# A change to a kernel

A Trainium2 kernel in raw Bass. Each change is traced through the code before it is run; then its result is given, and at the end why.

## The kernel

This version passes the check below. Parts that the changes do not touch are left out, as marked.

~~~python
from contextlib import ExitStack
import concourse.bass as bass
from concourse import mybir
ALU = mybir.AluOpType
ACT = mybir.ActivationFunctionType
F32 = mybir.dt.float32
F16 = mybir.dt.float16
I32 = mybir.dt.int32
P = 128
H = P // 2
CH = 512
NC = 4
LEAKY = 0.0003
# ... lines 14 to 17 left out
B_SCORE, B_GR, B_GU = B_R, B_R, B_Z
B_PAIR = (B_XH, B_A2)
# ... lines 20 to 24 left out
B_SHIFT = B_XH
# ... lines 26 to 36 left out
PACK_ATT, N_ATT = columns([("W1b", P), ("W1c", P), ("W1a_W1d_W2", 2 * P + H), ("w3", 1),
                           ("b1", 1), ("b2", 1), ("b3", 1)])
PACK_REST, N_REST = columns([("gated", 6 * P), ("b_gated", 3), ("gamma", 2), ("beta", 2), ("mean", 2), ("var", 2),
                             ("D1", 4 * P), ("D2", 2 * P), ("F", 1), ("b_d1", 2), ("b_d2", 1), ("b_f", 1)])
def rec_kernel(nc, xs, pack_gru, pack_state, pack_att, pack_rest, out):
    T = xs.shape[0] - 1
# ... lines 43 to 62 stand in the diff
        return low % NC == TILED % NC and has(low - TILED)
# ... lines 64 to 81 stand in the diff
        def sem(name):
            return ctx.enter_context(nc.semaphore(name))
        p_gru = sb("p_gru", [P, N_GRU])
        p_state = sb("p_state", [P, N_STATE])
        p_att = sb("p_att", [P, N_ATT])
        p_rest = sb("p_rest", [P, N_REST])
        w_hi = sb("w_hi", [P, NW, P], F16)
# ... lines 89 to 95 stand in the diff
        b_zr = sb("b_zr", [P, 2])
        b_keep = sb("b_keep", [P, 1])
        bn_t = sb("bn_t", [P, 6, 2])
        x32 = sb("x32", [P, NC, CH])
        x_hi = sb("x_hi", [P, NC, CH], F16)
        x_lo = sb("x_lo", [P, NC, CH], F16)
        h32 = sb("h32", [P, NC, CH])
        h_hi = sb("h_hi", [P, HIST, CH], F16)
        h_lo = sb("h_lo", [P, HIST, CH], F16)
        g32 = sb("g32", [P, NC, CH])
        g_hi = sb("g_hi", [P, NC, CH], F16)
        g_lo = sb("g_lo", [P, NC, CH], F16)
        news = sb("news", [P, NC, CH])
        w_d1 = sb("w_d1", [P, 4 * P])
# ... lines 110 to 116 stand in the diff
        d = sb("d", [P, 2, CH])
        hn = sb("hn", [P, 2, CH])
        hn_hi = sb("hn_hi", [P, NC, CH], F16)
# ... lines 120 to 134 stand in the diff
        y2p, y2 = hn, news
        y = c_news[:, 0, :]
        ps = ctx.enter_context(nc.psum_tensor("ps", [P, 8, CH], F32))
# ... lines 138 to 142 left out
        gru_landed, input_landed, state_landed = sem("gru_landed"), sem("input_landed"), sem("state_landed")
        att_landed, rest_landed = sem("att_landed"), sem("rest_landed")
        news_landed = [sem(f"news_landed{c}") for c in range(NC)]
        x_landed = [sem(f"x_landed{c}") for c in range(NC)]
        zeroed, warm = sem("zeroed"), sem("warm")
        prep = sem("prep")
        b_ready = sem("b_ready")
        reset_half, reset_split = sem("reset_half"), sem("reset_split")
        input_half, input_split = sem("input_half"), sem("input_split")
        state_half, state_split = sem("state_half"), sem("state_split")
        att_half, att_split = sem("att_half"), sem("att_split")
        gated_half, gated_split = sem("gated_half"), sem("gated_split")
        bn_ready = sem("bn_ready")
        news_pe, c_ready = sem("news_pe"), sem("c_ready")
        xhi_ready, xlo_ready = sem("xhi_ready"), sem("xlo_ready")
        r_pe, hh_pe, z_pe, xh_pe = sem("r_pe"), sem("hh_pe"), sem("z_pe"), sem("xh_pe")
        r_ready, z_ready, hc_ready = sem("r_ready"), sem("z_ready"), sem("hc_ready")
        t1_ready, t2_ready = sem("t1_ready"), sem("t2_ready")
        d_ready, e_ready, h_ready = sem("d_ready"), sem("e_ready"), sem("h_ready")
        d_early = sem("d_early")
        hhi_ready, hlo_ready = sem("hhi_ready"), sem("hlo_ready")
        hn_ready, hnhi_ready, hnlo_ready = sem("hn_ready"), sem("hnhi_ready"), sem("hnlo_ready")
        a1_pe, a1p_ready, a1hi_ready, a1lo_ready = sem("a1_pe"), sem("a1p_ready"), sem("a1hi_ready"), sem("a1lo_ready")
        a2_pe, a2p_ready = [sem(f"a2_pe{p}") for p in range(2)], [sem(f"a2p_ready{p}") for p in range(2)]
        a2hi_ready, a2lo_ready = [sem(f"a2hi_ready{p}") for p in range(2)], [sem(f"a2lo_ready{p}") for p in range(2)]
        score_pe, s_ready = sem("score_pe"), sem("s_ready")
        rows_stored, score_landed = sem("rows_stored"), sem("score_landed")
        gr_pe, ghh_pe, gxh_pe, gu_pe = sem("gr_pe"), sem("ghh_pe"), sem("gxh_pe"), sem("gu_pe")
        gr_ready, gu_ready, gc_ready = sem("gr_ready"), sem("gu_ready"), sem("gc_ready")
        gt1_ready, gt2_ready, gus_ready = sem("gt1_ready"), sem("gt2_ready"), sem("gus_ready")
        gd_ready, ge_ready, g_ready = sem("gd_ready"), sem("ge_ready"), sem("g_ready")
        ghi_ready, glo_ready = sem("ghi_ready"), sem("glo_ready")
        newshi_ready, newslo_ready = sem("newshi_ready"), sem("newslo_ready")
        d1_scaled, d1_half, d1_split = sem("d1_scaled"), sem("d1_half"), sem("d1_split")
        shift_pe, b1_ready = sem("shift_pe"), sem("b1_ready")
        d1_pe, y1p_ready, y1_ready = sem("d1_pe"), sem("y1p_ready"), sem("y1_ready")
        d2_pe, y2p_ready, y2_ready = sem("d2_pe"), sem("y2p_ready"), sem("y2_ready")
        f_pe, y_ready, y_stored = sem("f_pe"), sem("y_ready"), sem("y_stored")
        block = ctx.enter_context(nc.Block())
        @block.sync
        def _(sp):
            def load_x(step, c):
                return sp.dma_start(x32[:, c, :], xs[step, :, c * CH:(c + 1) * CH])
            def load_news(c):
                sp.dma_start(news[:, c, :], xs[T, :, c * CH:(c + 1) * CH]).then_inc(news_landed[c], 16)
            first = PACK_GRU["b"].stop
            sp.dma_start(p_gru[:, 0:first], pack_gru[:, 0:first]).then_inc(gru_landed, 16)
            sp.dma_start(p_gru[:, first:], pack_gru[:, first:]).then_inc(input_landed, 16)
            load_x(0, 1).then_inc(x_landed[1], 16)
            load_x(0, 2).then_inc(x_landed[2], 16)
            load_x(0, 3).then_inc(x_landed[3], 16)
            sp.dma_start(p_state[:, :], pack_state).then_inc(state_landed, 16)
            sp.dma_start(p_att[:, :], pack_att).then_inc(att_landed, 16)
            load_news(0)
            load_news(1)
# ... lines 198 to 210 stand in the diff
            load_step(1, 1)
            load_news(3)
            load_step(1, 2)
            load_step(1, 3)
            sp.dma_start(p_rest[:, :], pack_rest).then_inc(rest_landed, 16)
            for c in range(NC):
# ... lines 217 to 240 stand in the diff
        @block.gpsimd
        def _(pool):
            g = nc.gpsimd
            g.memset(hn_hi[:, 0, :], 0.0).then_inc(warm, 1)
            g.memset(ones[:, :], 1.0).then_inc(zeroed, 1)
            g.memset(g32[:, :, :], 0.0).then_inc(zeroed, 1)
            def state_news(item, count):
                c, k = item % NC, item % 2
                if isinstance(item, int) and item < NC:
                    pool.wait_ge(news_landed[c], 16)
                pool.wait_ge(h_ready, count)
                g.tensor_tensor(hn[:, k, :], h32[:, c, :], news[:, c, :], ALU.mult).then_inc(hn_ready, 1)
            def state_news_low(item, count):
                k = item % 2
                pool.wait_ge(hnhi_ready, count)
                g.tensor_tensor(hn_lo[:, item % NC, :], hn[:, k, :], hn_hi[:, item % NC, :], ALU.subtract).then_inc(hnlo_ready, 1)
            def state_low(item, count):
                c = item % NC
                pool.wait_ge(hhi_ready, count)
                g.tensor_tensor(h_lo[:, item % HIST, :], h32[:, c, :], h_hi[:, item % HIST, :], ALU.subtract).then_inc(hlo_ready, 1)
            def input_low(item, count):
                c = item % NC
                pool.wait_ge(xhi_ready, count)
                g.tensor_tensor(x_lo[:, c, :], x32[:, c, :], x_hi[:, c, :], ALU.subtract).then_inc(xlo_ready, 1)
            def split_state():
# ... lines 266 to 270 left out
                g.tensor_tensor(lo, p_state[:, :], hi, ALU.subtract).then_inc(state_split, 1)
            def early(low):
                if low + 2 >= NC + 2:
                    if low == NC:
                        pool.wait_ge(xlo_ready, NC + 2)
                    input_low(low + 2, low + 3)
                if has(low - LAG - 1):
                    gated_share(low - LAG - 1, low - LAG, 4 * NC)
                if has(low - 1):
# ... lines 280 to 289 stand in the diff
            split_state()
            def slot(s0, off):
                low = off + (s0 if isinstance(s0, int) else LOOP_LO)
                def at(lag):
                    return s0 + (off - lag + 1)
                def landed(lag):
                    return 4 * (s0 + (off - lag - (low - lag) % NC)) + 16
                if has(low - LAG - 4) and has(low - LAG - 4 + NC):
                    c = (low - LAG - 4) % NC
                    pool.wait_ge(ghi_ready, at(LAG + 4))
                    g.tensor_tensor(g_lo[:, c, :], g32[:, c, :], g_hi[:, c, :], ALU.subtract).then_inc(glo_ready, 1)
                if has(low - 1):
                    state_news(low - 1, at(1))
                if has(low - LAG - 1):
# ... lines 304 to 310 stand in the diff
                if has(low):
                    c, k = low % NC, low % 2
                    pool.wait_ge(hc_ready, at(0))
                    g.tensor_tensor(d[:, k, :], h32[:, c, :], hc[:, k, :], ALU.subtract).then_inc(d_ready, EARLY + 1 if low == EARLY else 1)
# ... lines 315 to 318 left out
            for s in range(EARLY, LOOP_LO):
                slot(s - s % NC, s % NC)
            with pool.Fori(LOOP_LO, LOOP_HI, HIST) as s0:
                for off in range(HIST):
                    slot(s0, off)
            for s in range(LOOP_HI, ITEMS):
                slot(s - s % NC, s % NC)
            def gated_low(item):
                c = item % NC
                pool.wait_ge(ghi_ready, item + 1)
                g.tensor_tensor(g_lo[:, c, :], g32[:, c, :], g_hi[:, c, :], ALU.subtract).then_inc(glo_ready, 1)
            def late(low):
                item = low - LAG
                if low == ITEMS:
                    gated_low(item - 4)
                if low == ITEMS:
# ... lines 335 to 341 stand in the diff
                    gated_low(item - 3)
                elif low <= SHORT + 1:
                    gated_low(item - 3 if low <= SHORT else item - 2)
                if SHORT <= low < LAST - 1:
                    gated_low(item - 2 if low == SHORT else item - 1)
                if ITEMS <= low < ITEMS + NC:
                    c = low - ITEMS
                    pool.wait_ge(newshi_ready, c + 1)
                    g.tensor_tensor(news_lo[:, c, :], news[:, c, :], news_hi[:, c, :], ALU.subtract).then_inc(newslo_ready, 1)
                if low == ITEMS + NC:
                    pool.wait_ge(d1_half, 1)
                    g.tensor_tensor(d1_lo, w_d1[:, :], d1_hi, ALU.subtract).then_inc(d1_split, 1)
# ... lines 354 to 356 left out
        def _(act):
            a = nc.scalar
            a.dma_start(x32[:, 0, :], xs[0, :, 0:CH]).then_inc(x_landed[0], 16)
            act.wait_ge(zeroed, 1)
            a.activation(spare[:, :], ones[:, 0:1], ACT.Sigmoid)
            def reset_first(c):
                act.wait_ge(r_pe, c + 1)
                a.activation(r[:, c % 2, :], ps[:, B_R0[c % 2], :], ACT.Sigmoid, bias=b_zr[:, 1:2]).then_inc(r_ready, 1)
            def candidate_first(c):
                act.wait_ge(t2_ready, c + 1)
                a.activation(hc[:, c % 2, :], t[:, c % 2, :], ACT.Tanh, bias=b_h).then_inc(hc_ready, 1)
            def update_first(c):
                act.wait_ge(z_pe, c + 1)
                a.activation(ps[:, B_Z0[c], :], ps[:, B_Z0[c], :], ACT.Sigmoid, bias=b_keep[:, 0:1],
                             scale=-1.0).then_inc(z_ready, 1)
            def state_high(item, count):
                act.wait_ge(h_ready, count)
                a.activation(h_hi[:, item % HIST, :], h32[:, item % NC, :], ACT.Copy).then_inc(hhi_ready, 1)
            def state_news_high(item, count):
                act.wait_ge(hn_ready, count)
                a.activation(hn_hi[:, item % NC, :], hn[:, item % 2, :], ACT.Copy).then_inc(hnhi_ready, 1)
# ... lines 378 to 380 left out
            def news_part(c):
                act.wait_ge(news_pe, c + 1)
                a.activation(c_news[:, c, :], ps[:, B_NEWS[c], :], ACT.Identity,
                             bias=p_att[:, PACK_ATT["b1"]]).then_inc(c_ready, 1)
            def input_high(item, landed, freed):
# ... lines 386 to 389 left out
                a.activation(x_hi[:, c, :], x32[:, c, :], ACT.Copy).then_inc(xhi_ready, 2 if isinstance(item, int) and item == 1 else 1)
# ... lines 391 to 394 left out
            def split_gated_high(k):
                act.wait_ge(rest_landed, 16)
                hi = w_hi[:, GW_U + 3 * k:GW_U + 3 * k + 3, :].rearrange("p k m -> p (k m)")
                a.activation(hi, p_rest[:, PACK_REST["gated"]][:, 3 * k * P:(3 * k + 3) * P], ACT.Copy).then_inc(gated_half, 1)
# ... lines 399 to 426 left out
            relu_1_high(0, 1)
            second_high(2)
            def relu_2(p, count):
# ... lines 430 to 450 stand in the diff
                act.wait_ge(r_pe, low + 1)
                a.activation(r[:, low % 2, :], ps[:, B_R, :], ACT.Sigmoid, bias=b_zr[:, 1:2]).then_inc(r_ready, 1)
# ... lines 453 to 459 stand in the diff
                if low == NC:
                    news_part(3)
                    relu_1_high(1, 2)
# ... lines 463 to 469 stand in the diff
                act.wait_ge(z_pe, low + 1)
                a.activation(ps[:, B_Z, :], ps[:, B_Z, :], ACT.Sigmoid, bias=b_zr[:, 0:1]).then_inc(z_ready, 1)
                if low == NC:
                    state_news_high(3, 4)
                    relu_1_high(2, 3)
                if has(low - LAG - 3):
                    act.wait_ge(g_ready, low - LAG - 2)
                    a.activation(g_hi[:, (low - LAG - 3) % NC, :], g32[:, (low - LAG - 3) % NC, :], ACT.Copy).then_inc(ghi_ready, 1)
# ... lines 478 to 482 left out
            def slot(s0, off):
                low = off + (s0 if isinstance(s0, int) else LOOP_LO)
                def at(lag):
                    return s0 + (off - lag + 1)
# ... lines 487 to 496 stand in the diff
                        a.activation(ps[:, B_GXH, :], ps[:, B_GXH, :], ACT.Tanh, bias=b_gated[:, 2:3]).then_inc(gc_ready, 1)
                    else:
                        act.wait_ge(gt2_ready, late(LAG + 1))
                        a.activation(ps[:, B_GXH, :], gt[:, (low - LAG - 1) % 2, :], ACT.Tanh, bias=b_gated[:, 2:3]).then_inc(gc_ready, 1)
                if has(low - 1):
# ... lines 502 to 508 stand in the diff
                if has(low - 2):
                    relu_1_high(low - 2, at(2))
                if has(low - 1):
                    state_news_high(low - 1, at(1))
                if has(low - LAG):
                    act.wait_ge(gu_pe, at(LAG))
                    a.activation(gu[:, (low - LAG) % 2, :], ps[:, B_GU, :], ACT.Sigmoid, bias=b_gated[:, 0:1]).then_inc(gu_ready, 1)
                if has(low + 3):
                    input_high(low + 3, 4 * (s0 + (off + 3 - (low + 3) % NC)) + 16, at(1))
                if has(low):
                    k = low % 2
                    act.wait_ge(t2_ready, at(0))
                    a.activation(hc[:, k, :], t[:, k, :], ACT.Tanh, bias=b_h).then_inc(hc_ready, 1)
                if has(low - LAG - 3) and has(low - LAG - 3 + NC):
                    c = (low - LAG - 3) % NC
                    act.wait_ge(g_ready, at(LAG + 3))
                    a.activation(g_hi[:, c, :], g32[:, c, :], ACT.Copy).then_inc(ghi_ready, 1)
                if has(low - LAG):
                    act.wait_ge(gr_pe, late(LAG))
                    a.activation(gr[:, (low - LAG) % 2, :], ps[:, B_GR, :], ACT.Sigmoid, bias=b_gated[:, 1:2]).then_inc(gr_ready, 1)
                if has(low):
                    act.wait_ge(z_pe, at(0))
                    a.activation(ps[:, B_Z, :], ps[:, B_Z, :], ACT.Sigmoid, bias=b_zr[:, 0:1]).then_inc(z_ready, 1)
            for s in range(NC, EARLY):
                early(s)
            for s in range(EARLY, LOOP_LO):
                slot(s - s % NC, s % NC)
            with act.Fori(LOOP_LO, LOOP_HI, HIST) as s0:
                for off in range(HIST):
                    slot(s0, off)
            b_f = p_rest[:, PACK_REST["b_f"]]
            for s in range(LOOP_HI, ITEMS):
                slot(s - s % NC, s % NC)
            def head_1(c):
                for k in range(2):
# ... lines 544 to 546 left out
                    a.activation(y1p[c % 2][:, k, :], ps[:, B_D1[c][k], :], ACT.Identity,
                                 bias=b_leak[:, k:k + 1], scale=LEAKY).then_inc(y1p_ready, 1)
            def head_2(c):
                act.wait_ge(d2_pe, c + 1)
                a.activation(y2p[:, c % 2, :], ps[:, B_D2[c % 2], :], ACT.Identity,
                             bias=b_leak[:, 2:3], scale=LEAKY).then_inc(y2p_ready, 1)
            def head_out():
                act.wait_ge(f_pe, 1)
                a.activation(y[:, :], ps[:, B_F, :], ACT.Sigmoid, bias=b_f).then_inc(y_ready, 1)
            def gated_high(item):
                act.wait_ge(g_ready, item + 1)
                a.activation(g_hi[:, item % NC, :], g32[:, item % NC, :], ACT.Copy).then_inc(ghi_ready, 1)
# ... lines 559 to 575 stand in the diff
                    state_news_high(ITEMS - 1, ITEMS)
                if has(item):
                    act.wait_ge(gu_pe, item + 1)
                    act.wait_ge(gus_ready, item - 1)
                    a.activation(gu[:, item % 2, :], ps[:, B_GU, :], ACT.Sigmoid, bias=b_gated[:, 0:1]).then_inc(gu_ready, 1)
# ... lines 581 to 586 left out
                if has(item):
                    act.wait_ge(gr_pe, item - NC + 1)
                    a.activation(gr[:, item % 2, :], ps[:, B_GR, :], ACT.Sigmoid, bias=b_gated[:, 1:2]).then_inc(gr_ready, 1)
                if SHORT <= low < LAST - 1:
                    gated_high(item - 1)
                if ITEMS <= low < ITEMS + NC:
# ... lines 593 to 595 left out
                    a.activation(news_hi[:, c, :], news[:, c, :], ACT.Copy).then_inc(newshi_ready, 1)
                if low == ITEMS + NC:
                    act.wait_ge(d1_scaled, 2)
                    a.activation(d1_hi, w_d1[:, :], ACT.Copy).then_inc(d1_half, 1)
# ... lines 600 to 611 left out
        def _(dve):
            v = nc.vector
            def split(lo, src, half, ready):
# ... lines 615 to 617 left out
                v.tensor_copy(hi_part, src).then_inc(half, 1)
                dve.wait_ge(half, 1)
                v.tensor_tensor(lo_part, src, hi_part, ALU.subtract).then_inc(ready, 1)
            def split_gated_low(k):
# ... lines 622 to 624 left out
                v.tensor_tensor(lo, p_rest[:, PACK_REST["gated"]][:, 3 * k * P:(3 * k + 3) * P], hi, ALU.subtract).then_inc(gated_split, 1)
            att_cols = 2 * P + H
            att_w = p_att[:, PACK_ATT["W1a_W1d_W2"]]
            att_hi = w_hi[:, A_HS:A_HS + 3, :].rearrange("p k m -> p (k m)")[:, 0:att_cols]
            att_lo = w_lo[:, A_HS:A_HS + 3, :].rearrange("p k m -> p (k m)")[:, 0:att_cols]
            def prepare_att_1():
                w1a, w1b, w1c = att_w[:, 0:P], p_att[:, PACK_ATT["W1b"]], p_att[:, PACK_ATT["W1c"]]
                dve.wait_ge(att_landed, 16)
                v.tensor_tensor(w1_news[:, :], w1b, w1c, ALU.add).then_inc(prep, 1)
                v.tensor_tensor(w1a, w1a, w1b, ALU.subtract).then_inc(prep, 1)
            def split_att_high():
                dve.wait_ge(prep, 2)
                v.tensor_copy(att_hi, att_w).then_inc(att_half, 1)
            def split_att_low():
                dve.wait_ge(att_half, 1)
                v.tensor_tensor(att_lo, att_w, att_hi, ALU.subtract).then_inc(att_split, 1)
            def prepare_att_2():
                w3 = p_att[:, PACK_ATT["w3"]]
                v.tensor_scalar(w3_col[:, 0:1], w3, 0.0, None, ALU.is_gt).then_inc(prep, 1)
                v.tensor_scalar(w3_col[:, 1:2], w3, 0.0, None, ALU.is_lt).then_inc(prep, 1)
                v.scalar_tensor_tensor(out=w3_col[:, 3:4], in0=w3, scalar=-1.0, in1=w3,
                                       op0=ALU.mult, op1=ALU.max).then_inc(prep, 1)
                v.memset(w3_pair[:, :], 0.0).then_inc(prep, 1)
                dve.wait_ge(prep, 6)
# ... lines 649 to 659 stand in the diff
            def attention_1_low(item, count):
                k = item % NC
                dve.wait_ge(a1hi_ready, count)
                v.scalar_tensor_tensor(out=a1_lo[:, k, :], in0=ps[:, att_bank(item), :], scalar=0.0,
                                       in1=a1_hi[:, k, :], op0=ALU.max, op1=ALU.subtract).then_inc(a1lo_ready, 1)
            def gated_difference(item, count):
                dve.wait_ge(gc_ready, count)
                v.tensor_tensor(ps[:, gxh_bank(item), :], ps[:, gxh_bank(item), :], g32[:, item % NC, :], ALU.subtract).then_inc(gd_ready, 1)
            def gated_step(item, count):
                dve.wait_ge(gd_ready, count)
                dve.wait_ge(gus_ready, count)
                v.tensor_tensor(ps[:, gxh_bank(item), :], ps[:, gxh_bank(item), :], gus[:, item % 2, :], ALU.mult).then_inc(ge_ready, 1)
# ... lines 672 to 681 left out
            def bn_guess():
                dve.wait_ge(bn_ready, 2)
                v.tensor_scalar(root.bitcast(I32), u.bitcast(I32), -1, RSQRT_MAGIC, ALU.mult, ALU.add).then_inc(bn_ready, 1)
            def bn_square(i):
                dve.wait_ge(bn_ready, 3 * i + 3)
                v.tensor_tensor(u, root, root, ALU.mult).then_inc(bn_ready, 1)
            def bn_error(i):
                dve.wait_ge(bn_ready, 3 * i + 4)
                v.scalar_tensor_tensor(out=u, in0=u, scalar=-0.5, in1=var, op0=ALU.mult, op1=ALU.mult).then_inc(bn_ready, 1)
            def bn_root(i):
                dve.wait_ge(bn_ready, 3 * i + 5)
                v.scalar_tensor_tensor(out=root, in0=u, scalar=1.5, in1=root, op0=ALU.add, op1=ALU.mult).then_inc(bn_ready, 1)
            def bn_scale():
                dve.wait_ge(bn_ready, 3 * NEWTON + 3)
                v.tensor_tensor(scale, root, p_rest[:, PACK_REST["gamma"]], ALU.mult).then_inc(bn_ready, 1)
            def bn_mean():
                dve.wait_ge(bn_ready, 3 * NEWTON + 4)
                v.scalar_tensor_tensor(out=u, in0=scale, scalar=-1.0, in1=p_rest[:, PACK_REST["mean"]],
                                       op0=ALU.mult, op1=ALU.mult).then_inc(bn_ready, 1)
# ... lines 701 to 704 left out
            def scale_d1(k):
                dve.wait_ge(bn_ready, 3 * NEWTON + 4)
                half = slice(2 * k * P, 2 * (k + 1) * P)
                v.tensor_scalar(w_d1[:, half], dw1[:, half], scale[:, k:k + 1], None, ALU.mult).then_inc(d1_scaled, 1)
            def shift_bias():
                dve.wait_ge(shift_pe, 1)
                v.tensor_tensor(b_d1[:, :], p_rest[:, PACK_REST["b_d1"]], ps[:, B_SHIFT, 0:2], ALU.add).then_inc(b1_ready, 1)
                v.tensor_scalar(b_leak[:, 2:3], b_d2, LEAKY, None, ALU.mult).then_inc(b1_ready, 1)
                dve.wait_ge(b1_ready, 1)
                v.tensor_scalar(b_leak[:, 0:2], b_d1[:, :], LEAKY, None, ALU.mult).then_inc(b1_ready, 1)
# ... lines 715 to 721 stand in the diff
                                       in1=r[:, k, :], op0=ALU.add, op1=ALU.mult).then_inc(t1_ready, NC + 1 if low == NC else 1)
                if has(low - LAG - 1):
                    gated_difference(low - LAG - 1, low - LAG)
                    gated_step(low - LAG - 1, low - LAG)
                    gated_state(low - LAG - 1, low - LAG)
                dve.wait_ge(c_ready, min(low - 1, NC))
# ... lines 728 to 734 stand in the diff
                attention_1_low(item, item + 1)
                dve.wait_ge(hc_ready, low + 1)
                v.tensor_tensor(d[:, k, :], h32[:, low % NC, :], ps[:, B_HC, :], ALU.subtract).then_inc(d_early, 1)
                dve.wait_ge(d_early, low - NC + 1)
                dve.wait_ge(z_ready, low + 1)
                v.tensor_tensor(d[:, k, :], d[:, k, :], ps[:, B_Z, :], ALU.mult).then_inc(e_ready, NC + 1 if low == NC else 1)
                dve.wait_ge(e_ready, low + 1)
                v.tensor_tensor(h32[:, low % NC, :], d[:, k, :], ps[:, B_HC, :], ALU.add).then_inc(h_ready, 1)
# ... lines 743 to 750 left out
            def slot(s0, off):
                low = off + (s0 if isinstance(s0, int) else LOOP_LO)
                def at(lag):
                    return s0 + (off - lag + 1)
# ... lines 755 to 767 stand in the diff
                    dve.wait_ge(r_ready, at(0))
                    v.scalar_tensor_tensor(out=t[:, k, :], in0=ps[:, B_HH, :], scalar=b_hs,
                                           in1=r[:, k, :], op0=ALU.add, op1=ALU.mult).then_inc(t1_ready, 1)
# ... lines 771 to 781 left out
                known = low if isinstance(s0, int) else None
# ... lines 783 to 786 left out
                if known == LOOP_HI:
                    bn_error(0)
                if known == LOOP_HI + 1:
                    bn_square(1)
                if known == LOOP_HI + 2:
                    bn_root(1)
                if known == LOOP_HI + 3:
                    bn_error(2)
                if has(low - LAG):
# ... lines 796 to 798 left out
                    v.tensor_tensor(gt[:, k, :], gr[:, k, :], ps[:, B_GHH, :], ALU.mult).then_inc(gt1_ready, 1)
# ... lines 800 to 803 left out
                if known == LOOP_HI:
                    bn_root(0)
                if known == LOOP_HI + 1:
                    bn_error(1)
                if known == LOOP_HI + 2:
# ... lines 809 to 843 left out
            def new_state_first(c):
                dve.wait_ge(hc_ready, c + 1)
                dve.wait_ge(z_ready, c + 1)
                v.tensor_tensor(h32[:, c, :], hc[:, c % 2, :], ps[:, B_Z0[c], :], ALU.mult).then_inc(h_ready, 1)
# ... lines 848 to 866 left out
            for s in range(EARLY, LOOP_LO):
                slot(s - s % NC, s % NC)
            with dve.Fori(LOOP_LO, LOOP_HI, HIST) as s0:
                for off in range(HIST):
                    slot(s0, off)
            for s in range(LOOP_HI, ITEMS):
# ... lines 873 to 881 left out
                v.scalar_tensor_tensor(out=y2[:, c, :], in0=ps[:, B_D2[c % 2], :], scalar=b_d2,
                                       in1=y2p[:, c % 2, :], op0=ALU.add, op1=ALU.max).then_inc(y2_ready, 1)
# ... lines 884 to 895 stand in the diff
                    attention_1_low(low - 2, low - 1)
                if low == LAST - 2:
                    head_1(0, 0)
                    head_1(0, 1)
                if has(item):
# ... lines 901 to 903 left out
                    v.tensor_tensor(gt[:, k, :], gr[:, k, :], ps[:, B_GHH, :], ALU.mult).then_inc(gt1_ready, 1)
# ... lines 905 to 932 left out
        def _(pe):
            m = nc.tensor
            def split_product(bank, w, hi, lo, start, stop):
# ... lines 936 to 949 left out
            def attention_1(item, count):
                c, k, bank = item % HIST, item % NC, att_bank(item)
                pe.wait_ge(hlo_ready, count)
                split_product(bank, A_HS, h_hi[:, c, :], h_lo[:, c, :], start=True, stop=False)
                pe.wait_ge(hnlo_ready, count)
                split_product(bank, A_HN, hn_hi[:, k, :], hn_lo[:, k, :], start=False, stop=True).then_inc(a1_pe, 1)
            def candidate_state(item, count):
                pe.wait_ge(hlo_ready, count)
                return split_product(B_HH, U_H, h_hi[:, item % HIST, :], h_lo[:, item % HIST, :], start=True, stop=True).then_inc(hh_pe, 1)
# ... lines 959 to 961 left out
            def first_item(bank, w, done):
                m.matmul(ps[:, bank, :], p_gru[:, PACK_GRU[w]], x32[:, 0, :], start=True, stop=True).then_inc(done, 1)
            pe.wait_ge(gru_landed, 16)
            pe.wait_ge(x_landed[0], 16)
# ... lines 966 to 970 left out
            for c in range(1, NC):
                x = (x_hi[:, c, :], x_lo[:, c, :])
                pe.wait_ge(xlo_ready, c + 1)
# ... lines 974 to 989 left out
            candidate_state(0, 1)
            def scores(count, bank=B_SCORE):
# ... lines 992 to 1001 stand in the diff
                    for k in range(2):
                        done = m.matmul(ps[k * H:(k + 1) * H, B_PAIR[p], :], w[:, A_2, 0:H], a1[:, 2 * p + k, :],
                                        start=w is w_hi and a1 is a1_hi, stop=a1 is a1_lo)
                done.then_inc(a2_pe[p], NC)
            def early(low):
                x = (x_hi[:, low % NC, :], x_lo[:, low % NC, :])
                h = (h_hi[:, (low - NC) % HIST, :], h_lo[:, (low - NC) % HIST, :])
                hg = (h_hi[:, (low - LAG) % HIST, :], h_lo[:, (low - LAG) % HIST, :])
# ... lines 1010 to 1017 left out
                def candidate_part():
                    pe.wait_ge(t1_ready, low + 1)
# ... lines 1020 to 1026 stand in the diff
                split_product(B_R, U_R, *h, start=False, stop=True).then_inc(r_pe, 1)
                attention_part()
                if has(low - LAG):
# ... lines 1030 to 1035 left out
                if pairs_of(low - 1):
                    pe.wait_ge(a2lo_ready[0], paired(low - 1))
                pe.wait_ge(t2_ready, low)
# ... lines 1039 to 1045 stand in the diff
                elif low == NC:
                    pe.wait_ge(h_ready, NC)
                else:
# ... lines 1049 to 1062 left out
                if low > FIRST_SCORED and score_of(low):
                    pe.wait_ge(r_ready, low + 1)
                    scores(scored(low))
                if pairs_of(low):
# ... lines 1067 to 1070 left out
                    if low == TILED:
                        pe.wait_ge(c_ready, NC)
                    else:
                        pe.wait_ge(a2lo_ready[1], paired(low - NC))
                    attention_2(1)
            def slot(s0, off):
                low = off + (s0 if isinstance(s0, int) else LOOP_LO)
                def at(lag):
                    return s0 + (off - lag + 1)
                def late(lag):
                    return s0 + (off - lag + 1 - NC)
                def parts(hi, lo, n, lag):
                    k = (low - lag) % n
# ... lines 1084 to 1183 left out
            def head_2(c):
# ... lines 1185 to 1188 left out
                bank = B_D2[c % 2]
# ... lines 1190 to 1192 left out
            def head_out():
                pe.wait_ge(y2_ready, NC)
                for c in range(NC):
                    done = m.matmul(ps[32 * c:32 * c + 1, B_F, :], p_rest[:, PACK_REST["F"]], y2[:, c, :],
# ... lines 1197 to 1200 left out
            def late(low):
# ... lines 1202 to 1241 left out
                if low == ITEMS + 3:
                    pe.wait_ge(bn_ready, 3 * NEWTON + 6)
                    pe.wait_ge(a2lo_ready[0], ITEMS)
                    for k in range(2):
                        for part in range(2):
                            done = m.matmul(ps[:, B_SHIFT, k:k + 1], dw1[:, (2 * part + k) * P:(2 * part + k + 1) * P],
# ... lines 1248 to 1307 left out
~~~

## The check

Each version is built for the chip and then run in the instruction-level simulator with its race detector on. The run must end, and the outputs must be finite and agree with the reference within bounds. A version can fail by a data race, a semaphore race, a deadlock, NaN or inf, wrong values, a read of memory that it has not written, or a refusal by the build. The simulator fills memory that was never written with NaN and refuses most reads of bytes that still belong to an earlier tile. The race detector takes semaphore waits and drains, with what follows from them, as order. Queue order serves between TensorE's matmuls and transposes, except in the row-tile case below; on another engine it does not order a compute instruction's write after an earlier compute instruction's read, whatever the distance. It also counts as data races, when nothing orders them, two engines on one PSUM bank and 32-partition quadrant, reads included; two matmuls from different row tiles of one tiling mode into one bank and quadrant; and two Pool instructions in which different Q7 cores both read or both write the same 16 partitions, the cores being counted from each operand's start partition. A wait on an engine's compute instruction covers its earlier compute instructions. Most reads of SBUF or PSUM bytes last written under another tensor's name are refused, padding included.

## Change 1, to the kernel above

~~~diff
--- before.py
+++ after.py
@@ -43,20 +43,21 @@
     NB = xs.shape[2]
     assert NB == NC * CH and xs.shape[1] == P
     ITEMS = NC * T
-    LAG = 10
-    HIST = 3 * NC
-    LOOP_LO = 4 * NC
+    LAG = 14
+    HIST = 4 * NC
+    BLOCK = 2 * NC
+    LOOP_LO = 5 * NC
     LOOP_HI = ITEMS - NC
     LAST = ITEMS + LAG + 1
     SHORT = ITEMS + 4
     TILED = 5
-    SCORED = TILED + NC
+    SCORED = TILED + BLOCK
     FIRST_SCORED = SCORED - 1
     EARLY = LAG + NC
     LOW_DVE = 2
     WARM = 7
     SPLIT_X, SPLIT_G = LAG - 3, LAG + 1
-    assert (LOOP_HI - LOOP_LO) % HIST == 0
+    assert (LOOP_HI - LOOP_LO) % HIST == 0 and T % 2 == 0
     def has(item):
         return 0 <= item < ITEMS
     def pairs_of(low):
@@ -64,18 +65,20 @@
     def paired(n):
         return n - (TILED - NC)
     def scored(n):
-        if isinstance(n, int) and n in (FIRST_SCORED, ITEMS, LAST_SCORED):
-            return {FIRST_SCORED: NC, ITEMS: ITEMS - NC, LAST_SCORED: ITEMS}[n]
-        return n - (SCORED - NC)
+        if isinstance(n, int) and n in (FIRST_SCORED, LAST_SCORED):
+            return BLOCK if n == FIRST_SCORED else ITEMS
+        return n - (SCORED - BLOCK)
     def score_of(low):
-        return low in (FIRST_SCORED, ITEMS, LAST_SCORED) or (low % NC == SCORED % NC and NC <= low - SCORED < ITEMS - 2 * NC)
+        return low in (FIRST_SCORED, LAST_SCORED) or (low % BLOCK == SCORED % BLOCK and BLOCK <= low - SCORED <= ITEMS - 2 * BLOCK)
+    def pair_of(low, p):
+        return 2 * ((low - TILED) // NC % 2) + p
     def late_score_bank(low):
         return B_A1 if low == LAST_SCORED else B_SCORE
     def gxh_bank(item):
         return B_HH if isinstance(item, int) and item >= ITEMS - LAG and item % 2 else B_GXH
     def att_bank(item):
         return B_GXH if isinstance(item, int) and item < 2 * NC and item % 2 == 0 else B_A1
-    LAST_SCORED = ITEMS - NC + SCORED - 2
+    LAST_SCORED = ITEMS + 3
     with ExitStack() as ctx:
         def sb(name, shape, dt=F32):
             return ctx.enter_context(nc.sbuf_tensor(name, shape, dt))
@@ -89,7 +92,7 @@
         w_lo = sb("w_lo", [P, NW, P], F16)
         w1_news = sb("w1_news", [P, P])
         w3_col = sb("w3_col", [P, 4])
-        w3_pair = sb("w3_pair", [P, H], F16)
+        w3_pair = sb("w3_pair", [P, 32], F16)
         b_att2 = sb("b_att2", [P, 1])
         ones = sb("ones", [P, P])
         spare = sb("spare", [P, 1])
@@ -110,7 +113,7 @@
         b_d1 = sb("b_d1", [P, 2])
         b_leak = sb("b_leak", [P, 3])
         c_news = sb("c_news", [P, NC, CH])
-        score = sb("score", [P, NC, CH])
+        score = sb("score", [P, BLOCK, CH])
         r = sb("r", [P, 2, CH])
         t = sb("t", [P, 2, CH])
         hc = sb("hc", [P, 2, CH])
@@ -120,15 +123,14 @@
         hn_lo = sb("hn_lo", [P, NC, CH], F16)
         a1_hi = sb("a1_hi", [P, NC, CH], F16)
         a1_lo = sb("a1_lo", [P, NC, CH], F16)
-        a2_hi = sb("a2_hi", [P, 2, CH], F16)
-        a2_lo = sb("a2_lo", [P, 2, CH], F16)
+        a2_hi = sb("a2_hi", [P, NC, CH], F16)
+        a2_lo = sb("a2_lo", [P, NC, CH], F16)
         s_rows = sb("s_rows", [P, CH])
-        score_rows = nc.dram_tensor("score_rows", (NC, CH), F32, kind="Internal").ap()
+        score_rows = nc.dram_tensor("score_rows", (BLOCK, CH), F32, kind="Internal").ap()
         gr = sb("gr", [P, 2, CH])
         gu = sb("gu", [P, 2, CH])
         gt = sb("gt", [P, 2, CH])
         gus = sb("gus", [P, 2, CH])
-        late_scores = x32, h32
         news_hi, news_lo = x_hi, x_lo
         d1_hi, d1_lo = (w[:, D_1:D_1 + 4, :].rearrange("p k m -> p (k m)") for w in (w_hi, w_lo))
         y1p, y1 = (r, t), (hc, d)
@@ -198,13 +200,18 @@
             def load_step(step, c):
                 sp.wait_ge(xlo_ready, 4 * step + (c - 3))
                 load_x(step, c).then_inc(x_landed[c], 16)
-            def spread_scores(scored, used, stored):
+            def spread_scores(scored, stored, landed, first_used, second_used):
                 sp.wait_ge(s_ready, scored)
-                if used is not None:
-                    sp.wait_ge(gus_ready, used)
-                sp.dma_start(score_rows[:, :], s_rows[0:P:P // NC, :]).then_inc(rows_stored, 16)
+                if landed is not None:
+                    sp.wait_ge(score_landed, landed)
+                sp.dma_start(score_rows[:, :], s_rows[0:P:P // BLOCK, :]).then_inc(rows_stored, 16)
                 sp.wait_ge(rows_stored, stored)
-                sp.dma_start(score[:, :, :], score_rows.partition_broadcast(P)).then_inc(score_landed, 16)
+                if first_used is not None:
+                    sp.wait_ge(gus_ready, first_used)
+                sp.dma_start(score[:, 0:NC, :], score_rows[0:NC, :].partition_broadcast(P)).then_inc(score_landed, 16)
+                if second_used is not None:
+                    sp.wait_ge(gus_ready, second_used)
+                sp.dma_start(score[:, NC:, :], score_rows[NC:, :].partition_broadcast(P)).then_inc(score_landed, 16)
             sp.wait_ge(z_pe, 1)
             load_step(1, 0)
             load_news(2)
@@ -217,24 +224,21 @@
                 load_step(2, c)
             for c in range(NC):
                 load_step(3, c)
-                if c == 2:
-                    spread_scores(NC, None, 16)
-            with sp.Fori(4, T) as step:
+            for c in range(NC):
+                load_step(4, c)
+                if c == 1:
+                    spread_scores(BLOCK, 16, None, None, None)
+            for c in range(NC):
+                load_step(5, c)
+            with sp.Fori(6, T, 2) as step:
                 for c in range(NC):
                     load_step(step, c)
                     if c == 2:
-                        spread_scores(4 * step - 8, NC * (step - 3), 16 * step - 32)
-            spread_scores(ITEMS - 8, ITEMS - 12, 16 * (T - 2))
-            def spread_late(k):
-                sp.wait_ge(s_ready, ITEMS - NC + NC * k)
-                sp.wait_ge(score_landed, 16 * (T - 2 + k))
-                sp.dma_start(score_rows[:, :], s_rows[0:P:P // NC, :]).then_inc(rows_stored, 16)
-                sp.wait_ge(rows_stored, 16 * (T - 1 + k))
-                sp.dma_start(late_scores[k][:, :, :], score_rows.partition_broadcast(P)).then_inc(score_landed, 16)
-            sp.wait_ge(xlo_ready, ITEMS)
-            spread_late(0)
-            sp.wait_ge(hlo_ready, ITEMS)
-            spread_late(1)
+                        spread_scores(4 * step - 8, 8 * step - 16, 16 * step - 64, 4 * step - 20, 4 * step - 16)
+                for c in range(NC):
+                    load_step(step + 1, c)
+            for last in (ITEMS - BLOCK, ITEMS):
+                spread_scores(last, 2 * last, 4 * last - 32, last - 12, last - 8)
             sp.wait_ge(y_ready, 1)
             sp.dma_start(out, y[0:P:P // NC, :]).then_inc(y_stored, 16)
             sp.wait_ge(y_stored, 16)
@@ -280,10 +284,10 @@
                     state_news(low - 1, low)
                     state_low(low - 1, low)
                     state_news_low(low - 1, low)
-            def gated_share(item, count, landed, rows=score):
+            def gated_share(item, count, landed):
                 pool.wait_ge(gu_ready, count)
                 pool.wait_ge(score_landed, landed)
-                g.tensor_tensor(gus[:, item % 2, :], gu[:, item % 2, :], rows[:, item % NC, :], ALU.mult).then_inc(gus_ready, 1)
+                g.tensor_tensor(gus[:, item % 2, :], gu[:, item % 2, :], score[:, item % BLOCK, :], ALU.mult).then_inc(gus_ready, 1)
             pool.wait_ge(xlo_ready, LOW_DVE)
             for c in range(LOW_DVE, NC):
                 input_low(c, c + 1)
@@ -304,7 +308,7 @@
                     c, k = (low - LAG - 1) % NC, (low - LAG - 1) % 2
                     pool.wait_ge(gu_ready, at(LAG + 1))
                     pool.wait_ge(score_landed, landed(LAG + 1))
-                    g.tensor_tensor(gus[:, k, :], gu[:, k, :], score[:, c, :], ALU.mult).then_inc(gus_ready, 1)
+                    g.tensor_tensor(gus[:, k, :], gu[:, k, :], score[:, (low - LAG - 1) % BLOCK, :], ALU.mult).then_inc(gus_ready, 1)
                 if has(low - 1):
                     state_news_low(low - 1, at(1))
                     state_low(low - 1, at(1))
@@ -335,7 +339,7 @@
                     state_news(ITEMS - 1, ITEMS)
                 if item >= ITEMS - LAG + 2:
                     pool.wait_ge(ge_ready, item - 2)
-                gated_share(item - 1, item, 16 * ((item - 1) // NC + 1), score if item <= ITEMS - 2 * NC else late_scores[(item - 1) // NC - T + 2])
+                gated_share(item - 1, item, 16 * ((item - 1) // NC + 1))
                 if low == ITEMS:
                     state_news_low(ITEMS - 1, ITEMS)
                     state_low(ITEMS - 1, ITEMS)
@@ -430,21 +434,21 @@
                 act.wait_ge(a2_pe[p], count)
                 a.activation(ps[:, B_PAIR[p], :], ps[:, B_PAIR[p], :], ACT.Relu, bias=b_att2[:, 0:1],
                              scale=w3_col[:, 3:4]).then_inc(a2p_ready[p], NC)
-            def high_2(p, count):
+            def high_2(p, low, count):
                 act.wait_ge(a2p_ready[p], count)
-                a.activation(a2_hi[:, p, :], ps[:, B_PAIR[p], :], ACT.Copy).then_inc(a2hi_ready[p], NC)
+                a.activation(a2_hi[:, pair_of(low, p), :], ps[:, B_PAIR[p], :], ACT.Copy).then_inc(a2hi_ready[p], NC)
             def score_rows_of(count, stored, bank=B_SCORE):
                 act.wait_ge(score_pe, count)
                 if stored is not None:
                     act.wait_ge(rows_stored, stored)
                 a.activation(s_rows[:, :], ps[:, bank, :], ACT.Sigmoid,
-                             bias=p_att[:, PACK_ATT["b3"]]).then_inc(s_ready, NC)
+                             bias=p_att[:, PACK_ATT["b3"]]).then_inc(s_ready, BLOCK)
             def early(low):
                 if pairs_of(low - 1):
                     if low - 1 == TILED:
                         act.wait_ge(prep, 8)
                     relu_2(0, paired(low - 1))
-                    high_2(0, paired(low - 1))
+                    high_2(0, low - 1, paired(low - 1))
                 if has(low - LAG - 1):
                     act.wait_ge(gxh_pe, low - LAG)
                     a.activation(ps[:, B_GXH, :], ps[:, B_GXH, :], ACT.Tanh, bias=b_gated[:, 2:3]).then_inc(gc_ready, 1)
@@ -453,7 +457,7 @@
                 state_high(low - 1, low)
                 if pairs_of(low - 1):
                     relu_2(1, paired(low - 1))
-                    high_2(1, paired(low - 1))
+                    high_2(1, low - 1, paired(low - 1))
                 if has(low - LAG):
                     act.wait_ge(gu_pe, low - LAG + 1)
                     a.activation(gu[:, (low - LAG) % 2, :], ps[:, B_GU, :], ACT.Sigmoid, bias=b_gated[:, 0:1]).then_inc(gu_ready, 1)
@@ -463,7 +467,7 @@
                 else:
                     state_news_high(low - 1, low)
                     if low == FIRST_SCORED:
-                        score_rows_of(NC, None)
+                        score_rows_of(BLOCK, None)
                     relu_1_high(low - 2, low - 1)
                 act.wait_ge(t2_ready, low + 1)
                 a.activation(ps[:, B_HC, :], t[:, low % 2, :], ACT.Tanh, bias=b_h).then_inc(hc_ready, 1)
@@ -487,10 +491,10 @@
                 def late(lag):
                     return s0 + (off - lag + 1 - NC)
                 if score_of(low - 1):
-                    score_rows_of(scored(s0 + (off - 1)), 4 * scored(s0 + (off - 1)) - 16)
+                    score_rows_of(scored(s0 + (off - 1)), 2 * scored(s0 + (off - 1)) - 16)
                 if pairs_of(low - 1):
                     relu_2(0, paired(s0 + (off - 1)))
-                    high_2(0, paired(s0 + (off - 1)))
+                    high_2(0, low - 1, paired(s0 + (off - 1)))
                 if has(low - LAG - 1):
                     if low - LAG - 1 < NC:
                         act.wait_ge(gxh_pe, at(LAG + 1))
@@ -502,7 +506,7 @@
                     state_high((low - 1) % HIST, at(1))
                 if pairs_of(low - 1):
                     relu_2(1, paired(s0 + (off - 1)))
-                    high_2(1, paired(s0 + (off - 1)))
+                    high_2(1, low - 1, paired(s0 + (off - 1)))
                 if has(low):
                     act.wait_ge(r_pe, at(0))
                     a.activation(r[:, low % 2, :], ps[:, B_R, :], ACT.Sigmoid, bias=b_zr[:, 1:2]).then_inc(r_ready, 1)
@@ -559,17 +563,17 @@
             def late(low):
                 item = low - LAG
                 if score_of(low - 1):
-                    score_rows_of(scored(low - 1), 4 * scored(low - 1) - 16, late_score_bank(low - 1))
+                    score_rows_of(scored(low - 1), 2 * scored(low - 1) - 16, late_score_bank(low - 1))
                 if pairs_of(low - 1):
                     relu_2(0, ITEMS)
-                    high_2(0, ITEMS)
+                    high_2(0, low - 1, ITEMS)
                 act.wait_ge(gt2_ready, item - NC)
                 a.activation(ps[:, gxh_bank(item - 1), :], gt[:, (item - 1) % 2, :], ACT.Tanh, bias=b_gated[:, 2:3]).then_inc(gc_ready, 1)
                 if low == ITEMS:
                     state_high((ITEMS - 1) % HIST, ITEMS)
                 if pairs_of(low - 1):
                     relu_2(1, ITEMS)
-                    high_2(1, ITEMS)
+                    high_2(1, low - 1, ITEMS)
                 if has(low - 2):
                     relu_1_high(low - 2, low - 1)
                 if low == ITEMS:
@@ -649,11 +653,11 @@
                 v.tensor_tensor(w3_col[:, 2:3], w3_col[:, 0:1], w3_col[:, 1:2], ALU.subtract).then_inc(prep, 1)
                 v.tensor_tensor(b_att2[:, :], p_att[:, PACK_ATT["b2"]], w3_col[:, 3:4], ALU.mult).then_inc(prep, 1)
                 dve.wait_ge(prep, 8)
-                v.tensor_scalar(w3_pair[0:H, 0:H // 2], ones[0:H, 0:H // 2], w3_col[0:H, 2:3], None, ALU.mult).then_inc(prep, 1)
-                v.tensor_scalar(w3_pair[H:P, H // 2:H], ones[H:P, 0:H // 2], w3_col[H:P, 2:3], None, ALU.mult).then_inc(prep, 1)
-            def low_2(p, count):
+                v.tensor_scalar(w3_pair[0:H, 0:16], ones[0:H, 0:16], w3_col[0:H, 2:3], None, ALU.mult).then_inc(prep, 1)
+                v.tensor_scalar(w3_pair[H:P, 16:32], ones[H:P, 0:16], w3_col[H:P, 2:3], None, ALU.mult).then_inc(prep, 1)
+            def low_2(p, low, count):
                 dve.wait_ge(a2hi_ready[p], count)
-                v.tensor_tensor(a2_lo[:, p, :], ps[:, B_PAIR[p], :], a2_hi[:, p, :], ALU.subtract).then_inc(a2lo_ready[p], NC)
+                v.tensor_tensor(a2_lo[:, pair_of(low, p), :], ps[:, B_PAIR[p], :], a2_hi[:, pair_of(low, p), :], ALU.subtract).then_inc(a2lo_ready[p], NC)
             def attention_1_news(item, count):
                 dve.wait_ge(a1_pe, count)
                 v.tensor_tensor(ps[:, att_bank(item), :], c_news[:, item % NC, :], ps[:, att_bank(item), :], ALU.add).then_inc(a1p_ready, 1)
@@ -715,7 +719,7 @@
             def early(low):
                 k = low % 2
                 if pairs_of(low - 1):
-                    low_2(0, paired(low - 1))
+                    low_2(0, low - 1, paired(low - 1))
                 dve.wait_ge(hh_pe, low - NC + 1)
                 dve.wait_ge(r_ready, low + 1)
                 v.scalar_tensor_tensor(out=t[:, k, :], in0=ps[:, B_HH, :], scalar=b_hs,
@@ -728,7 +732,7 @@
                 item = low - 2 if low > NC else 1
                 attention_1_news(item, item + 1)
                 if pairs_of(low - 1):
-                    low_2(1, paired(low - 1))
+                    low_2(1, low - 1, paired(low - 1))
                 dve.wait_ge(t1_ready, low + 1)
                 dve.wait_ge(xh_pe, low + 1)
                 v.tensor_tensor(t[:, k, :], t[:, k, :], ps[:, B_XH, :], ALU.add).then_inc(t2_ready, 1)
@@ -755,13 +759,13 @@
                 def late(lag):
                     return s0 + (off - lag + 1 - NC)
                 if pairs_of(low - 1):
-                    low_2(0, paired(s0 + (off - 1)))
+                    low_2(0, low - 1, paired(s0 + (off - 1)))
                 if has(low - 2):
                     attention_1_news(low - 2, at(2))
                 if has(low - LAG - 1):
                     gated_difference(low - LAG - 1, at(LAG + 1))
                 if pairs_of(low - 1):
-                    low_2(1, paired(s0 + (off - 1)))
+                    low_2(1, low - 1, paired(s0 + (off - 1)))
                 if has(low):
                     k = low % 2
                     dve.wait_ge(hh_pe, late(0))
@@ -884,12 +888,12 @@
             def late(low):
                 item = low - LAG
                 if pairs_of(low - 1):
-                    low_2(0, ITEMS)
+                    low_2(0, low - 1, ITEMS)
                 if has(low - 2):
                     attention_1_news(low - 2, low - 1)
                 gated_difference(item - 1, item)
                 if pairs_of(low - 1):
-                    low_2(1, ITEMS)
+                    low_2(1, low - 1, ITEMS)
                 gated_step(item - 1, item)
                 gated_state(item - 1, item)
                 if has(low - 2):
@@ -992,10 +996,10 @@
                 for p in range(2):
                     pe.wait_ge(a2lo_ready[p], count)
                 for part in (a2_hi, a2_lo):
-                    for p in range(2):
-                        done = m.matmul(ps[p * H:(p + 1) * H, bank, :], w3_pair[:, :], part[:, p, :],
+                    for q in range(NC):
+                        done = m.matmul(ps[32 * q:32 * (q + 1), bank, :], w3_pair[:, :], part[:, q, :],
                                         start=part is a2_hi, stop=part is a2_lo)
-                done.then_inc(score_pe, NC)
+                done.then_inc(score_pe, BLOCK)
             def attention_2(p):
                 done = None
                 for w, a1 in ((w_hi, a1_hi), (w_lo, a1_hi), (w_hi, a1_lo)):
@@ -1020,7 +1024,7 @@
                     candidate_state(low - NC + 1, low - NC + 2)
                 pe.wait_ge(r_ready, low)
                 if low == FIRST_SCORED + 1:
-                    pe.wait_ge(s_ready, NC)
+                    pe.wait_ge(s_ready, BLOCK)
                 pe.wait_ge(xlo_ready, low + 1)
                 split_product(B_R, W_R, *x, start=True, stop=False)
                 pe.wait_ge(hlo_ready, low - NC + 1)
@@ -1039,7 +1043,7 @@
                 split_product(B_XH, W_H, *x, start=True, stop=True).then_inc(xh_pe, 1)
                 if low == FIRST_SCORED:
                     pe.wait_ge(r_ready, low + 1)
-                    scores(NC)
+                    scores(BLOCK)
                 if has(low - LAG):
                     candidate_part()
                     pe.wait_ge(gu_ready, low - LAG + 1)
~~~

### Trace

**Step 1. The hunks in order.**
- Constants: `LAG` 10→14, `HIST` 12→16, `BLOCK` = 8, `LOOP_LO` 16→20, `SCORED` = 13, `FIRST_SCORED` = 12, `EARLY` = 18, and the assert gains `T % 2 == 0`.
- Helpers: `scored`, `score_of`, new `pair_of`, `LAST_SCORED` = ITEMS+3.
- Buffers: `w3_pair` 64→32 columns, `score` 4→8 slots, `a2_hi`/`a2_lo` 2→4 slots, `score_rows` 4→8 rows, `late_scores` removed.
- SP: `spread_scores` stores 8 rows, then issues two broadcasts, both incrementing `score_landed`; the late spreads are folded in.
- Pool: `gated_share` and the slot read `score[:, item % BLOCK, :]`.
- ACT: `high_2` takes its slot from `pair_of`; `s_ready` rises by 8; `rows_stored` waits use `2 * scored - 16`.
- DVE: `w3_pair` halves of 16 columns; `low_2` slot from `pair_of`.
- PE: `scores` issues four 32-column products per part; `score_pe` rises by 8; one `s_ready` wait is 8.

**Step 2. Loop shape.** The assert asks (4T−24) % 16 == 0, so T % 4 == 2. The old assert gave T % 3 == 2, and T = 50 meets both. T comes from the inputs, whose shape is not printed. With T = 50: ITEMS = 200, `LOOP_HI` = 196, and 196−20 = 176 = 11·16. The trip length 16 is a multiple of 8 and of 4, so the static parities of `low` hold in every trip.

**Step 3. Space.** `h_hi`/`h_lo` grow 8 KiB, `score` 8 KiB, and the a2 pair 4 KiB, about 20 KiB in all. The printed buffers with the weights estimated come to about 192 KiB per partition, against about 208 KiB usable. NW and some column tables are left out, but the margin is not within 5 KiB on this estimate.

**Step 4. Do the score rows match the items?** `pair_of(5, p)` = p, `pair_of(9, p)` = 2+p, `pair_of(13, p)` = p, `pair_of(17, p)` = 2+p. `scores` writes `ps[32 * q:32 * (q + 1), bank, :]` from slot q. The first 16 weight columns come from partitions 0:64, the next 16 from 64:128. Row 32q therefore belongs to item 2q and row 32q+16 to 2q+1. `s_rows[0:P:P // BLOCK, :]` takes rows 0, 16, ..., 112, which is items 0 to 7 of the block, and Pool reads `item % BLOCK`. The mapping is right.

**Step 5. Are the products legal?** K is 128 partitions, M is 32, and starts are 0, 32, 64 and 96. All four share one row tile and lie in separate quadrants. Each `start=True` clears only its own quadrant, as the Trainium skill's PSUM page states for trn2, so no partial sum is lost. `w3_pair` is wholly zeroed before its two halves are filled.

**Step 6. Score schedule.** Scores run at low 12 (count 8), 21 (16), 29 (24), ..., ITEMS−3 = 197 (192), and 203 (200). `scored(21)` = 21−5 = 16. At low 12 the wait `a2lo_ready[p]` ≥ 8 is met by `low_2` at low 10 with `paired(9)` = 8. At 203 the slots are from lows 197 and 201: `pair_of` gives 0,1 and 2,3. Every group is scored once.

**Step 7. Reuse of a2 slots.** Slots 0,1 are rewritten by ACT at low 14 after `a2_pe` ≥ 12, an increment of PE work issued after the scores of low 12. The wait on that engine covers its earlier ones. For low 21 the PE slot's order is left out, so it is not judged.

**Step 8. SP counters.** First call: 8, rows 16. Step 6: `s_ready` 16, rows 32, prior landed 32, uses 4 and 8. Step 8: 24, 48, 64, 12, 16. Step 48 asks for `s_ready` 184. Then last = 192 asks rows 384, landed 736, uses 180 and 184; last = 200 asks rows 400, landed 768. Each block adds 16 to `rows_stored` and 32 to `score_landed`: 23 blocks before last = 192 give 736. The numbers agree.

**Step 9. Does the schedule stall?** Item 0's share falls at low 15, after scores at 12. Item 8's share is at low 23; it needs the spread that follows low 21's scores and `gus_ready` 8, set by item 7 at low 22. At the end, item 192 is used at low 207 and its scores come at 203. No cycle shows in the printed lines.

**Step 10. DRAM and rows reuse.** `score_rows` is rewritten after `score_landed` reaches 32, then 64, when all earlier broadcasts have landed in full. ACT rewrites `s_rows` after `rows_stored` ≥ `2 * scored - 16`, 16 for count 16. Both close.

**Step 11. What does Pool's landing wait prove?** SP now runs:
`sp.dma_start(score[:, 0:NC, :], ...).then_inc(score_landed, 16)`
`sp.dma_start(score[:, NC:, :], ...).then_inc(score_landed, 16)`
For the first block both `used` arguments are None, so nothing stands between them. Pool's `gated_share(0, 1, 4 * NC)` waits `score_landed` ≥ 16 and reads `score[:, 0, :]`. Either transfer's increments can bring the counter to 16: for instance eight from each. The DMA page of the Trainium skill says completion is not FIFO per issuing engine and warns of exactly two DMAs in flight sharing one semaphore.

**Step 12. Does a later block close it?** At step 6, the second broadcast waits only `gus_ready` ≥ 8, meaning items 4 to 7 are used. It does not wait for the first broadcast of this block (items 8 to 11). Pool's wait for 48 can again be fed by both. `score_landed` is read by SP only before the next block's store, at 32 or 64. Nothing closes the question; it repeats in every block.

**Step 13. Was this so before?** The old spread issued one broadcast, and the next followed `gus_ready` of its items or an explicit `score_landed` wait, so one increment at a time was pending. Other paired loads, such as `x_landed[c]` and `news_landed[c]`, have their own semaphores. The new pair is the first of its kind in the printed lines.

**Step 14. Weighing.** Indices, tiles, counts and reuse close. The fault that remains is the wait for 16 on `score_landed`, which two unordered DMA increments can meet, at the first block. The resulting read of `score[:, 0:NC, :]` would be unordered as well, but the ambiguous wait is the root and should be met first. The forecast is a semaphore race; the doubt is whether the detector treats DMAs of one queue as ordered.

Verdict before the run: it fails with a semaphore race (chance of passing: 30 in 100).

### Result

The version failed with a semaphore race.

~~~text
SemaphoreRace: Pool (I-353) waits for semaphore $165 score_landed >= 16, which can be met by SP (I-96) (incremented it to 16) and also by SP (I-97) (incremented it to 32): on hardware the wait may pass after either.
~~~

## Trying a fix

Step 11 found it: Pool I-353 is item 0's wait for `score_landed` >= 16, while SP I-96 and I-97 are the two broadcasts of `spread_scores`, taking the counter to 16 and 32. The second must be issued only after the first has landed in full.

~~~diff
--- before.py
+++ after.py
@@ -210,4 +210,5 @@
                     sp.wait_ge(gus_ready, first_used)
                 sp.dma_start(score[:, 0:NC, :], score_rows[0:NC, :].partition_broadcast(P)).then_inc(score_landed, 16)
+                sp.wait_ge(score_landed, 2 * stored - 16)
                 if second_used is not None:
                     sp.wait_ge(gus_ready, second_used)
~~~

With `stored` 16 and 32, the new wait asks for 16 and 48, the counts of each block's first broadcast; the last asks for 784. The second increment is then ordered after the counted one, in every block. The landing needs nothing from Pool, so no cycle appears. No buffer or semaphore is added. The remaining risk is a fault of the enlarged pipeline in left-out lines that the first message hid. Chance of passing: 77 in 100.

The patched version passed the check.

The run confirms that the wait for `2 * stored - 16` before the second broadcast ends the race, with the 8-row blocks kept and no further fault found; the patched version was not run on a chip. The patch cures the fault. It gives up the overlap of the two broadcasts of one block. Another place to mend is the semaphore itself: one for each half of `score`, with Pool's waits and counts chosen by half, and with SP waiting for both before it stores to `score_rows` again.

## Why change 1 failed

The rule is the one that the Trainium skill's DMA page gives: DMAs in flight that share a semaphore can fill a count between them. Between the increments of two DMAs, as here, the one that a wait does not count is safe only when it is ordered after the wait or after the counted one.

Before the change, SP's wait for `gus_ready` `NC * (step - 3)` covered Pool shares that had themselves waited for the previous broadcast. The late spreads waited on `score_landed` directly.

The fault can also show on a chip: the same page reports stale partitions from two DMAs sharing a semaphore. Not run on a chip here.

The trace in hindsight. The forecast was right, and step 11 decided it. The result settles step 14's doubt whether the detector takes DMAs of one queue as ordered, as far as these two broadcasts' increments of `score_landed` go: it does not.

Step 9 is false where item 8 "needs the spread that follows low 21's scores and `gus_ready` 8". Its wait is 4·8 + 16 = 48, which the block's first broadcast fills after 32, and that broadcast waits for `gus_ready` 4. The 8 gates only the second broadcast.

Step 3's 192 KiB is an estimate, step 2's T = 50 was assumed, and step 7 left the slot's PE order open because lines are left out. The patched version passed without a change to any of these, so none of them hid a fault that the check finds.

To carry over. When one DMA is split into two on the same semaphore and a consumer waits for the first count, check that the second increment is ordered after the first DMA has landed in full or after the consumer's wait. If neither holds, the wait does not prove that the first has landed. Either such an order is added, or each part in flight gets its own semaphore, or the consumer waits for the full count of both where that makes no cycle.
